# A change to a kernel

A Trainium2 kernel in raw Bass. Each change is traced through the code before it is run; then its result is given, and at the end why.

## The inputs

From the reference program:

~~~python
kernel_name = 'mk_gnn_ffn_d4_gnn_r16_f70b1a'
~~~

The reference program's inputs, by name, type and shape:

~~~text
x: float32 [3125, 256]
src: int32 [103125]
dst: int32 [103125]
edge_attr_64: float32 [103125, 64]
edge_type_8: int32 [103125]
edge_weight: float32 [103125]
node_type_4: int32 [3125]
L0_gnn_w: float32 [256, 256]
L0_gnn_b: float32 [256]
L0_ffn_sW1: float32 [256, 256]
L0_ffn_sb1: float32 [256]
L0_ffn_sW2: float32 [256, 128]
L0_ffn_sb2: float32 [128]
L0_ffn_sW3: float32 [128, 256]
L0_ffn_sb3: float32 [256]
L0_ffn_eW1: float32 [4, 256, 128]
L0_ffn_eb1: float32 [4, 128]
L0_ffn_eW2: float32 [4, 128, 64]
L0_ffn_eb2: float32 [4, 64]
L0_ffn_eW3: float32 [4, 64, 256]
L0_ffn_eb3: float32 [4, 256]
L0_ffn_gW: float32 [256, 4]
L0_ffn_gb: float32 [4]
L1_gnn_k_linears: float32 [4, 256, 256]
L1_gnn_q_linears: float32 [4, 256, 256]
L1_gnn_v_linears: float32 [4, 256, 256]
L1_gnn_a_linears: float32 [4, 256, 256]
L1_gnn_relation_att: float32 [8, 4, 64, 64]
L1_gnn_relation_msg: float32 [8, 4, 64, 64]
L1_gnn_relation_pri: float32 [8, 4]
L1_gnn_skip: float32 [4]
L1_ffn_gamma: float32 [256]
L1_ffn_beta: float32 [256]
L1_ffn_Wr: float32 [256, 8]
L1_ffn_br: float32 [8]
L1_ffn_W1: float32 [8, 256, 512]
L1_ffn_b1: float32 [8, 512]
L1_ffn_W2: float32 [8, 512, 256]
L1_ffn_b2: float32 [8, 256]
L2_gnn_Wq: float32 [256, 256]
L2_gnn_Wk: float32 [256, 256]
L2_gnn_Wv: float32 [256, 256]
L2_gnn_W1: float32 [64, 256]
L2_gnn_b1: float32 [256]
L2_gnn_W2: float32 [256, 8]
L2_gnn_b2: float32 [8]
L2_gnn_Wo: float32 [256, 256]
L2_gnn_bo: float32 [256]
L2_ffn_Wr: float32 [256, 8]
L2_ffn_br: float32 [8]
L2_ffn_ln_g: float32 [8, 256]
L2_ffn_ln_b: float32 [8, 256]
L2_ffn_W1: float32 [8, 256, 1024]
L2_ffn_b1: float32 [8, 1024]
L2_ffn_W2: float32 [8, 1024, 256]
L2_ffn_b2: float32 [8, 256]
L3_gnn_W: float32 [256, 256]
L3_gnn_a_src: float32 [256]
L3_gnn_a_dst: float32 [256]
L3_gnn_bias: float32 [256]
L3_ffn_Wr: float32 [256, 8]
L3_ffn_br: float32 [8]
L3_ffn_W1: float32 [8, 256, 256]
L3_ffn_b1: float32 [8, 256]
L3_ffn_g1: float32 [8, 256]
L3_ffn_be1: float32 [8, 256]
L3_ffn_m1: float32 [8, 256]
L3_ffn_v1: float32 [8, 256]
L3_ffn_W2: float32 [8, 256, 256]
L3_ffn_b2: float32 [8, 256]
L3_ffn_g2: float32 [8, 256]
L3_ffn_be2: float32 [8, 256]
L3_ffn_m2: float32 [8, 256]
L3_ffn_v2: float32 [8, 256]
L3_ffn_Wo: float32 [8, 256, 256]
L3_ffn_bo: float32 [8, 256]
~~~

## The kernel

This version passes the check below. Parts that the changes do not touch are left out, as marked.

~~~python
from contextlib import ExitStack
import numpy as np
import concourse.bass as bass
from concourse import mybir
F32 = mybir.dt.float32
BF16 = mybir.dt.bfloat16
I32 = mybir.dt.int32
ACT = mybir.ActivationFunctionType
ALU = mybir.AluOpType
AX = mybir.AxisListType
P = 128
NODES, EDGES, D = 3125, 103125, 256
KK = D // P
TILES = -(-NODES // P)
NPAD = TILES * P
# ... lines 16 to 18 left out
BATCH = 13
BATCHES = CHUNKS // BATCH
PAIRS = [(j, min(2, BATCH - j)) for j in range(0, BATCH, 2)]
UNROLL = 5
GROUP = UNROLL * P
HALF = GROUP // 2
BLOCK = 2 * P
# ... lines 26 to 28 left out
RUN = 2
SLOT_BATCH, SLOT_UNIT = 16, 8
SLOTS = 864
SLOT_BATCHES = SLOTS // SLOT_BATCH
# ... lines 33 to 36 left out
GATHERED = P + 1
RECORDS = 1 + EPAD + P
EDGE_ROWS = -(-CHUNKS // P)
class Kernel:
    def __init__(self, nc, a):
# ... lines 42 to 50 stand in the diff
        return Phase(self)
class Phase:
    def __init__(self, k):
# ... lines 54 to 64 left out
    def sb(self, name, shape, dt=F32):
        return self.stack.enter_context(self.nc.sbuf_tensor(self._name(name), shape, dt))
    def ps(self, name, shape, dt=F32):
        return self.stack.enter_context(self.nc.psum_tensor(self._name(name), shape, dt))
    def sem(self, name):
        s = self.nc.alloc_semaphore(self._name(name))
        self.sems.append(s)
        return s
class Chain:
    def __init__(self, eng, sem):
        self.eng, self.sem, self.n, self.base = eng, sem, 0, 0
    def __call__(self, ins):
        self.n += 1
        ins.then_inc(self.sem, 1)
        self.eng.wait_ge(self.sem, self.base + self.n)
def hot_by(eng, k, out, values, width):
    shape = [P, BATCH, width]
    return eng.tensor_tensor(out, k.lane_iota[:, 0:width].unsqueeze(1).to_broadcast(shape),
                             values.unsqueeze(2).to_broadcast(shape), ALU.is_equal)
def setup(k):
# ... lines 85 to 88 left out
    k.lane_iota = nc.alloc_sbuf_tensor("lane_iota", [P, P], F32)
    k.lane_col = nc.alloc_sbuf_tensor("lane_col", [P, 1], F32)
    places = SLOT_ROWS * P
    k.slot_rel = nc.dram_tensor("slot_rel", [1, places * P], BF16, kind="Internal").ap()
    k.slot_pens = [nc.dram_tensor(f"slot_pen_{n}", [1, places * P], F32, kind="Internal").ap()
                   for n in ("same", "first", "last")]
    k.batch_links = nc.dram_tensor("batch_links", [places // SLOT_BATCH, LINKS], F32, kind="Internal").ap()
    k.slot_starts = nc.dram_tensor("slot_starts", [1, places], I32, kind="Internal").ap()
    k.slot_src, k.slot_typed = (nc.dram_tensor(n, [P, SLOTS], I32, kind="Internal").ap() for n in ("slot_src", "slot_typed"))
# ... lines 98 to 106 left out
def edge_records(k, records):
    nc, a = k.nc, k.a
    R = EDGE_ROWS
    spans = [(r, r * P, min(P, CHUNKS - r * P)) for r in range(R)]
    with k.phase() as ph:
# ... lines 112 to 115 left out
        turned = [ph.ps(f"turned{r}", [P, 512]) for r in range(R)]
        type_in, loaded, made, typed = (ph.sem(n) for n in ("type_in", "loaded", "made", "typed"))
        full, filled, stored, padded = (ph.sem(n) for n in ("full", "filled", "stored", "padded"))
        with nc.Block() as block:
            @block.sync
            def _(sp):
# ... lines 122 to 127 left out
                sp.dma_start(records[0:1, :], outer[0:1, :]).then_inc(stored, 16)
                sp.dma_start(records[1 + EPAD:1 + EPAD + P, :], outer[:, :]).then_inc(stored, 16)
                sp.wait_ge(filled, 1)
                for r, c, m in spans:
                    rows = records[1 + c * P:1 + (c + m) * P, :].rearrange("(c e) f -> c (e f)", e=P)
                    sp.dma_start(rows, fields[0:m, r, :, :].rearrange("p e f -> p (e f)")).then_inc(stored, 16)
                sp.wait_ge(stored, 16 * (2 + R))
            @block.gpsimd
            def _(pool):
                pool.memset(outer[:, :], 0).then_inc(padded, 1)
                pool.wait_ge(padded, 1)
                pool.memset(outer[:, 1:2], NO_NODE).then_inc(padded, 1)
                pool.memset(fields[:, :, :, :], 0).then_inc(made, 1)
# ... lines 141 to 153 left out
            def _(pe):
                pe.wait_ge(typed, 1)
                for r, c, m in spans:
                    pe.transpose(turned[r][0:m, 0:P], etype_f[:, c:c + m], k.ident[:, :]).then_inc(full, 1)
def align_edges(k):
    nc, a = k.nc, k.a
    Q, T = SLOT_ROWS, TILES
# ... lines 161 to 166 left out
    with k.phase() as ph:
# ... lines 168 to 177 left out
        nodes = ph.sb("nodes", [P, Q, GATHERED])
# ... lines 179 to 185 left out
        turned = [ph.ps(f"turned{q}", [P, 512]) for q in range(4)]
        consts, counted, summed, chained = (ph.sem(n) for n in ("consts", "counted", "summed", "chained"))
# ... lines 188 to 190 left out
        with nc.Block() as block:
# ... lines 192 to 203 left out
            def _(dve):
# ... lines 205 to 266 left out
                B = SLOT_BATCH
# ... lines 268 to 321 left out
def clear_rows(eng, tables, zeros, cleared):
    per_dma, n = zeros.shape[1] // D, 0
    for table in tables:
        for at in range(0, table.shape[0], P * per_dma):
            rows = min(per_dma, (table.shape[0] - at) // P)
            eng.dma_start(table[at:at + P * rows, :].rearrange("(p r) d -> p (r d)", p=P), zeros[:, 0:rows * D]
                          ).then_inc(cleared, 16)
            n += 1
            eng.wait_ge(cleared, 16 * n)
# ... lines 331 to 338 left out
        self.res = ph.sb("edge_res", [P, 2, JOB])
# ... lines 340 to 344 left out
        self.stored = [ph.sem(f"edge_stored{u}") for u in range(2)]
# ... lines 346 to 358 left out
    def load(self, sp, b, u):
        for h in range(2):
            edges = bass.ds(b * (JOBS * JOB) + h * (2 * JOB), 2 * JOB)
            sp.dma_start(self.attr[h * 64:(h + 1) * 64, u, :], self.k.a["attr"][:, edges]).then_inc(self.attr_in[u], 16)
    def store(self, sp, b, u):
        sp.wait_ge(self.r_out, b + 2)
        for q in range(JOBS):
            edges = bass.ds(b * (JOBS * JOB) + q * JOB, JOB)
            sp.dma_start(self.k.edge_bias[:, edges], self.res[q * QUAD:q * QUAD + 8, u, :]).then_inc(self.stored[u], 16)
# ... lines 368 to 407 left out
        hot_lane = ph.sb("hot_lane", [P, 2, BATCH, P], BF16)
# ... lines 409 to 416 left out
        zeros, zeroed, cleared = ph.sb("zeros", [P, 8 * D]), ph.sem("zeroed"), ph.sem("cleared")
# ... lines 418 to 542 left out
        counted, aggregated, rooted, done = (ph.sem(n) for n in ("counted", "aggregated", "rooted", "done"))
# ... lines 544 to 549 left out
                def _(sp):
                    sp.dma_start(gb[:, 0, :], gamma.to_broadcast([P, D])).then_inc(loaded, 16)
                    sp.dma_start(gb[:, 1, :], beta.to_broadcast([P, D])).then_inc(loaded, 16)
# ... lines 553 to 578 left out
            def _(act):
                act.wait_ge(rooted, 1)
                act.activation(std[:, :], std[:, :], ACT.Sqrt).then_inc(rooted, 1)
                act.wait_ge(rooted, 4)
                for t in range(split_at, TILES):
                    act.activation(out[:, t, :], src[:, t, :], ACT.Identity, bias=shift[:, t:t + 1],
                                   scale=std[:, t:t + 1]).then_inc(done, 1)
def node_tiles(k, ph, src, width, load, rhs, evacuate, store=None, stores=0, xT=None, links=0,
               stage_width=None):
    nc = k.nc
    ring = ph.sb("tile_ring", [P, UNROLL, D])
# ... lines 590 to 592 left out
    turned = [ph.ps(f"turned{i}", [P, 512]) for i in range(8 - 3 * banks)]
# ... lines 594 to 597 left out
    stored = [ph.sem(f"stored{u}") for u in range(UNROLL)]
# ... lines 599 to 628 left out
            def _(pool):
                with pool.Fori(0, bodies) as i:
                    for u in range(UNROLL):
                        t = i * UNROLL + u
                        pool.wait_ge(ringT_full, t + 1)
                        pool.tensor_copy(xT[:, :, bass.ds(t * P, P)], ringT[:, u, :, :]).then_inc(kept, 1)
# ... lines 635 to 672 left out
SUM_COPIES = 5
# ... lines 674 to 682 left out
        lane = ph.sb("lane", [P, 1])
        before = ph.sb("before", [P, 2, BATCH])
        junk = ph.sb("junk", [P, BATCH, P])
        target = ph.sb("target", [P, 2, BATCH], I32)
# ... lines 687 to 693 left out
        consts = ph.sem("consts")
# ... lines 695 to 816 left out
        xn = ph.sb("xn", [P, TILES, D])
        normalize(k, k.x, xn)
        w = ph.sb("gcn_w", [P, KK, D])
        def load(sp, sem):
            sp.dma_start(w[:, :, :], a["L0_gnn_w"]).then_inc(sem, 16)
            return 16
        def evacuate(dve, t, product, stage, step):
            return dve.tensor_scalar(stage, product[:, 0, 0:D], k.dinv[:, bass.ds(t, 1)], None, ALU.mult)
        def store(sp, t, stage, sem):
            sp.dma_start(table[bass.ds(t * P, P), :], stage).then_inc(sem, 16)
# ... lines 827 to 830 left out
        parts = ph.sb("parts", [P, SUM_COPIES, TILES, D])
        bias = ph.sb("gcn_bias", [P, D])
        loaded, chained = ph.sem("loaded"), ph.sem("chained")
        GROUPS = TILES // UNROLL
# ... lines 835 to 837 left out
            def _(sp):
                sp.dma_start(bias[:, :], a["L0_gnn_b"].to_broadcast([P, D])).then_inc(loaded, 16)
                for g in range(GROUPS):
                    rows = slice(g * GROUP, (g + 1) * GROUP)
                    for m in range(SUM_COPIES):
                        sp.dma_start(parts[:, m, g * UNROLL:(g + 1) * UNROLL, :],
                                     copies[m][rows, :].rearrange("(t p) d -> p t d", p=P)).then_inc(parts_in[g], 16)
# ... lines 845 to 858 left out
def gate_weights(k, logits, gates, experts, kind, bias=None, chosen=None):
    nc = k.nc
    E = experts
    shape = [P, TILES, E]
# ... lines 863 to 869 left out
        loaded, consts, chained, exps, exp_in = (ph.sem(n) for n in ("loaded", "consts", "chained", "exps", "exp_in"))
# ... lines 871 to 873 left out
            def _(sp):
                sp.dma_start(br[:, :], bias.to_broadcast([P, E])).then_inc(loaded, 16)
            @block.gpsimd
            def _(pool):
                pool.memset(low[:, :, :], 1.0).then_inc(consts, 1)
                pool.wait_ge(consts, 1)
                pool.affine_select(out=low[:, :, :], in_=low[:, :, :], compare_op=ALU.is_gt, fill=0.0,
                                   base=0, pattern=[[1, E], [-1, E]], channel_multiplier=0).then_inc(consts, 1)
            @block.scalar
            def _(act):
                for n in range(n_exp):
                    act.wait_ge(exp_in, n + 1)
                    act.activation(work[:, :, :], work[:, :, :], ACT.Exp).then_inc(exps, 1)
# ... lines 887 to 945 left out
def mixture(k, xT, spec, weights, out_bias, act_func, bias, scale=None, gates=None):
# ... lines 947 to 949 left out
    SLOTS = 4 if J % 4 == 0 else 3
    slots = min(2, E)
    GROUPS = TILES // UNROLL
    with k.phase() as ph:
        w = ph.sb("expert_w", [P, slots, spec.columns])
        hidden = [ph.sb(f"hidden{l}", [P, -(-n // P), GROUP]) for l, n in enumerate(spec.dims[1:-1])]
        b_out = ph.sb("out_bias", [P, E, D])
# ... lines 957 to 959 left out
        units = [ph.ps(f"unit{i}", [P, 512]) for i in range(SLOTS)]
# ... lines 961 to 963 left out
        unit_full, unit_out, out_full, out_out, chained = (ph.sem(n) for n in (
# ... lines 965 to 975 left out
        with nc.Block() as block:
            @block.sync
            def _(sp):
                sp.dma_start(b_out[:, :, :], out_bias.rearrange("o (e d) -> o e d", e=E).to_broadcast([P, E, D])
                             ).then_inc(bias_in, 16)
                def load(e, s, pair):
                    sp.wait_ge(out_full, e * TILES)
                    sp.dma_start(w[:, s, :], weights[bass.ds(e, 1), :, :].rearrange("o p c -> (o p) c")
                                 ).then_inc(w_in[s], 16)
                experts(sp, load)
# ... lines 986 to 1009 left out
            def _(pe):
                pe.sem_inc(out_full, TILES)
                def expert(e, s, pair):
                    pe.wait_ge(w_in[s], pair * 16 + 16)
                    pe.sem_inc(started, 1)
                    def group(g, n):
                        for j in range(J):
# ... lines 1017 to 1020 left out
                            for kk in range(K):
                                rows = min(P, spec.dims[l] - kk * P)
# ... lines 1023 to 1032 left out
                        L = len(spec.dims) - 2
                        K = -(-spec.dims[L] // P)
                        for u in range(UNROLL):
                            pe.wait_ge(out_out, n * UNROLL + u)
                            for kk in range(K):
                                rows = min(P, spec.dims[L] - kk * P)
# ... lines 1039 to 1047 left out
            def _(dve):
                dve.sem_inc(out_out, 1)
                dve.wait_ge(bias_in, 16)
                def expert(e, s, pair):
                    def group(g, n):
                        for u in range(UNROLL):
# ... lines 1054 to 1056 left out
                            dve.wait_ge(out_out, n * UNROLL + (u + 1))
# ... lines 1058 to 1070 left out
                            ins.then_inc(out_out, 1)
                    groups(dve, e, group)
                experts(dve, expert)
class Dispatch:
    def __init__(self, k, ph, experts, hidden, affine):
        self.experts, self.hidden, self.affine = experts, hidden, affine
        self.blocks = (2 * NPAD + experts * (BLOCK - 1)) // BLOCK
        assert self.blocks % 2 == 0
        self.chunks = hidden // P
# ... lines 1080 to 1094 stand in the diff
        before_me, ones = ph.sb("before_me", [P, P]), ph.sb("ones", [P, P])
        block_no = ph.sb("block_no", [P, NB])
        rank, ends = ph.sb("rank", [P, E, TILES]), ph.sb("ends", [P, E, TILES + 1])
        blocks, block_end, first = (ph.sb(n, [P, E]) for n in ("blocks", "block_end", "first"))
        blocks_i = ph.sb("blocks_i", [P, E], I32)
# ... lines 1100 to 1129 stand in the diff
                    step(dve.tensor_tensor_scan(ends[:, e, 1:TILES + 1], ones[:, 0:TILES], tiles_ps[:, :, e], 0.0,
                                                ALU.mult, ALU.add))
                step(dve.tensor_tensor(rank[:, :, :], ends[:, :, 0:TILES], lanes_ps[:, :, :].rearrange("p t e -> p e t"),
                                       ALU.add))
                step(dve.tensor_scalar(blocks[:, :], ends[:, :, TILES], float(BLOCK - 1), None, ALU.add))
# ... lines 1135 to 1139 left out
                step(dve.scalar_tensor_tensor(rank[:, :, :], first[:, :].unsqueeze(2).to_broadcast([P, E, TILES]),
                                              float(BLOCK), rank[:, :, :], ALU.mult, ALU.add))
                took = chosen[:, :, :].rearrange("p t e -> p e t")
                step(dve.tensor_scalar(work[:, :, :], took, -1.0, -float(2 ** 20), ALU.add, ALU.mult))
                step(dve.tensor_tensor(work[:, :, :], work[:, :, :], rank[:, :, :], ALU.add))
# ... lines 1145 to 1151 stand in the diff
                    step(dve.tensor_tensor(work[:, :, :], work[:, :, :], gates[:, :, :].rearrange("p t e -> p e t"), ALU.mult))
                    step(dve.tensor_reduce(d.gates[:, n, :], work[:, :, :].rearrange(by_tile), AX.X, ALU.add))
                step(dve.tensor_tensor(passed[:, :, :], block_no[:, :].unsqueeze(2).to_broadcast([P, NB, E]),
                                       block_end[:, :].unsqueeze(1).to_broadcast([P, NB, E]), ALU.is_ge))
# ... lines 1156 to 1162 stand in the diff
    with k.phase() as ph:
        w1, w2 = ph.sb("first_part", [P, 2, d.columns]), ph.sb("second_part", [P, E, C * D])
        b2 = ph.sb("out_bias", [P, E, D])
        rows = ph.sb("rows", [P, 2, 2, D])
        xT = ph.sb("xT", [P, KK, BLOCK])
        hid = ph.sb("hidden", [P, C, BLOCK])
        res = ph.sb("results", [P, 2, 2, D])
        t_ps = ph.ps("turned", [P, KK, BLOCK])
        units = [ph.ps(f"unit{n}", [P, 512]) for n in range(UNITS)]
        outs = [ph.ps(f"out{h}", [P, 512]) for h in range(2)]
        w1_in = [ph.sem(f"first_part_in{u}") for u in range(2)]
        rows_in = [ph.sem(f"rows_in{u}") for u in range(2)]
# ... lines 1175 to 1181 stand in the diff
        def blocks(eng, body):
            with eng.Fori(0, NB // 2 - 1) as i:
                for u in range(2):
                    body(i * 2 + u, u, i, True)
            for u in range(2):
                body(NB - 2 + u, u, NB // 2 - 1, u == 0)
        with nc.Block() as block:
            @block.sync
            def _(sp):
# ... lines 1191 to 1198 stand in the diff
                sp.dma_start(b2[:, :, :], out_bias.rearrange("o (e d) -> o e d", e=E).to_broadcast([P, E, D])
# ... lines 1200 to 1228 stand in the diff
                                               k.ident[:, :])
                    ins.then_inc(turned, 1)
                def compute(s, u, turn, more):
                    pe.wait_ge(xT_full, s + 1)
                    pe.wait_ge(w1_in[u], turn * 16 + 16)
# ... lines 1234 to 1244 left out
                    for h in range(2):
                        pe.wait_ge(out_out, s * 2 + (h + 1))
# ... lines 1247 to 1253 left out
            def _(act):
                act.sem_inc(unit_out, UNITS - 1)
                def hidden(s, u, turn, more):
                    act.wait_ge(out_full, s * 2 + 4)
                    for c in range(C):
                        act.wait_ge(unit_full, s * C + (c + 1))
                        act.activation(hid[:, c, :], units[c % UNITS][:, 0:BLOCK], ACT.Gelu,
                                       bias=w1[:, u, d.bias_at + c:d.bias_at + c + 1]).then_inc(unit_out, 1)
                blocks(act, hidden)
            @block.vector
            def _(dve):
                reg = dve.alloc_register(ph._name("expert"))
                dve.sem_inc(out_out, 2)
                dve.wait_ge(w2_in, 16 * (1 + E))
                def keep_rows(s, u, turn):
                    dve.wait_ge(turned, s + 1)
# ... lines 1270 to 1272 left out
                    dve.wait_ge(w1_in[u], turn * 16 + 16)
                    for kk in range(KK):
                        at = d.affine_at + 2 * kk
                        ins = dve.tensor_scalar(xT[:, kk, :], t_ps[:, kk, :], w1[:, u, at:at + 1], w1[:, u, at + 1:at + 2],
                                                ALU.mult, ALU.add)
                    ins.then_inc(xT_full, 1)
# ... lines 1279 to 1285 stand in the diff
                        dve.tensor_tensor(res[:, u, h, :], outs[h][:, 0:D], b2[:, bass.ds(e, 1), :].rearrange("p o d -> p (o d)"),
                                          ALU.add).then_inc(out_out, 1)
                keep_rows(0, 0, 0)
                blocks(dve, results)
def combine_visits(k, d):
    GROUPS = TILES // UNROLL
    with k.phase() as ph:
        got = ph.sb("got", [P, 2, TILES, D])
# ... lines 1294 to 1311 stand in the diff
                        for t in range(g * UNROLL, (g + 1) * UNROLL):
                            xt = k.x[:, t, :]
                            dve.scalar_tensor_tensor(xt, got[:, n, t, :], d.gates[:, n, t:t + 1], xt, ALU.mult, ALU.add
                                                     ).then_inc(added, 1)
# ... lines 1316 to 1323 stand in the diff
        wr = ph.sb("router", [P, KK, experts])
        def load(sp, sem):
            sp.dma_start(wr[:, :, :], router).then_inc(sem, 16)
            return 16
        def evacuate(dve, t, product, stage, step):
            return dve.tensor_copy(logits[:, bass.ds(t, 1), :], product[:, 0, 0:experts])
        node_tiles(k, ph, xn, experts, load, wr, evacuate, xT=xT)
# ... lines 1331 to 1335 left out
            def _(sp):
                for dst, src in pairs:
                    sp.dma_start(dst, src).then_inc(loaded, 16)
                sp.wait_ge(loaded, 16 * len(pairs))
def attention_pass(k, table, qs, heads, sums, bias=None):
    nc = k.nc
    H, B, HD, NB, U = heads, SLOT_BATCH, D // heads, SLOT_BATCHES, SLOT_UNIT
    W, R, E = H * (HD + 1), B * H, U * P
    GROUPS, HALF_U = B // RUN, U // 2
# ... lines 1345 to 1349 left out
    with k.phase() as ph:
        staged = ph.sb("index_staged", [P, 2, B], I32)
        rows = ph.sb("rows", [P, 4, U, 2 * D])
# ... lines 1353 to 1372 left out
        rows_in = [[ph.sem(f"rows_in{n}_{h}") for h in range(2)] for n in range(4)]
# ... lines 1374 to 1384 left out
        cleared, turning, loading = ph.sem("cleared"), ph.sem("turning"), ph.sem("loading")
# ... lines 1386 to 1402 left out
        with nc.Block() as block:
            @block.sync
            def _(sp):
# ... lines 1406 to 1419 left out
                def load_pens(t):
# ... lines 1421 to 1423 left out
                    for pen, pens in zip((same, in_first, in_last), k.slot_pens):
                        per_head = pens[:, bass.ds(b * (2 * E), 2 * E)].rearrange("o (j e) -> (o j) e", j=B)
                        sp.dma_start(pen[0:R, 0:P], per_head.unsqueeze(1).to_broadcast([B, H, P])).then_inc(pens_in, 16)
# ... lines 1427 to 1430 left out
                def load(t, first, left):
                    after, second = later(t, 1), later(t, 2)
                    if left > 1:
                        load_rel(second, 0)
                        load_rel(second, 1)
                    if left:
                        load_pens(after)
                    if left > 1 and bias is not None:
                        load_bias(second)
# ... lines 1440 to 1450 left out
            def _(pool):
                def gather(t, first, left):
# ... lines 1453 to 1652 left out
            def _(dve):
# ... lines 1654 to 1761 left out
                def batch(t, first, left):
                    before, after, second = later(t, -1), later(t, 1), later(t, 2)
# ... lines 1764 to 1824 left out
                dve.wait_ge(added, NB * GROUPS + 2)
def normalized_sums(k, sums, heads, out):
    HD = D // heads
# ... lines 1828 to 1831 left out
            def _(dve):
                step = Chain(dve, chained)
                step(dve.tensor_scalar(share[:, :, :], sums[:, :, :, HD], 0.5, None, ALU.max))
                step(dve.reciprocal(share[:, :, :], share[:, :, :]))
                for t in range(TILES):
                    ins = dve.tensor_tensor(out[:, t, :].rearrange("p (h d) -> p h d", h=heads), sums[:, t, :, 0:HD],
                                            share[:, t, :].unsqueeze(2).to_broadcast([P, heads, HD]), ALU.mult)
                step(ins)
def typed_tables(k, xn, kinds, qs, table):
    nc, a = k.nc, k.a
    HD = D // L1_HEADS
    R4 = RELS // 2
    PAIR = 2 * P
    TURNS = (TILES + 1) // 2
    with k.phase() as ph:
# ... lines 1847 to 1853 stand in the diff
        kvT = ph.sb("kvT", [P, 2, KK, PAIR])
        stage = ph.sb("stage", [P, 2, RELS, 2, D])
        rest = ph.sb("rest", [P, 2, D])
        m_ps = [ph.ps(f"masked{kk}", [P, TYPES, P]) for kk in range(KK)]
        kv_ps, q_ps = ph.ps("kv", [P, 2, KK, PAIR]), ph.ps("q", [P, 2, D])
        r_ps = [ph.ps(f"related{i}", [P, R4, P]) for i in range(3)]
        loaded, zeroed, blocked = ph.sem("loaded"), ph.sem("zeroed"), ph.sem("blocked")
# ... lines 1861 to 1863 left out
        stored, chained = [ph.sem(f"stored{h}") for h in range(2)], ph.sem("chained")
# ... lines 1865 to 1871 left out
        with nc.Block() as block:
            @block.sync
            def _(sp):
                sp.dma_start(weights[:, :, :, :, :], a["L1_gnn_w"]).then_inc(loaded, 16)
                sp.dma_start(pri[:, :, :], a["L1_gnn_pri"]).then_inc(loaded, 16)
                sp.wait_ge(zeroed, 1)
                for n, name in enumerate(("L1_gnn_att", "L1_gnn_msg")):
                    for h in range(2):
                        at = slice(h * HD, (h + 1) * HD)
                        for o in range(KK):
                            sp.dma_start(blocks[at, n, o, :, at], a[name][at, o, :, :]).then_inc(blocked, 16)
                def store(t, more):
                    for h in range(2):
                        for n in range(2):
                            sp.wait_ge(outs[n], t * J + (h + 1) * (J // 2))
                        sp.dma_start(table.rearrange("(n r) d -> n (r d)", r=RELS)[bass.ds(t * PAIR + h * P, P), :],
                                     stage[:, h, :, :, :].rearrange("p r n d -> p (r n d)")).then_inc(stored[h], 16)
                pairs(sp, store)
                for h in range(2):
                    sp.wait_ge(stored[h], 16 * TURNS)
            @block.gpsimd
# ... lines 1893 to 1901 stand in the diff
                    act.activation(ring[:, :, :], xn[:, bass.ds(t * 2, 2), :], ACT.Copy).then_inc(ring_full, 1)
                def empty(t):
# ... lines 1904 to 1907 left out
                def pair(t, more):
# ... lines 1909 to 1917 left out
                    for j in range(0, 2 * J, 2):
                        h, _, o, rels = job(j)
                        if j % J == 0:
                            act.wait_ge(stored[h], t * 16)
# ... lines 1922 to 1924 left out
                act.wait_ge(zeroed, 2)
# ... lines 1926 to 1929 left out
            def _(dve):
# ... lines 1931 to 1937 left out
                def mask(t):
                    shape = [P, 2 * TYPES, P]
# ... lines 1940 to 1943 left out
                def pair(t, more):
# ... lines 1945 to 1951 left out
                    for j in range(1, 2 * J, 2):
                        h, _, o, rels = job(j)
                        if j % J == 1:
                            dve.wait_ge(stored[h], t * 16)
# ... lines 1956 to 2003 left out
def layer1_gnn(k):
    nc, a = k.nc, k.a
    H, HD = L1_HEADS, D // L1_HEADS
    table = nc.dram_tensor("l1_kv", [RELS * (TILES + 1) * P, 2 * D], F32, kind="Internal").ap()
    with k.phase() as ph:
# ... lines 2009 to 2016 left out
                def _(sp):
                    sp.dma_start(types[:, :], a["type_lanes"]).then_inc(loaded, 16)
                    sp.dma_start(skip[:, :], a["L1_gnn_skip"].to_broadcast([P, TYPES])).then_inc(loaded, 16)
                @block.scalar
                def _(act):
                    act.wait_ge(loaded, 32)
                    act.activation(skip[:, :], skip[:, :], ACT.Sigmoid).then_inc(squashed, 1)
# ... lines 2024 to 2036 left out
        with k.phase() as inner:
            xn = inner.sb("xn", [P, TILES + 1, D])
# ... lines 2039 to 2044 left out
        def load(sp, sem):
            for y in range(TYPES):
                sp.dma_start(wa[:, :, y * D:(y + 1) * D], a["L1_gnn_wa"][:, y, :, :]).then_inc(sem, 16)
            return 16 * TYPES
# ... lines 2049 to 2058 left out
def layer2_gnn(k):
    nc, a = k.nc, k.a
    H = 8
    HD = D // H
    table = nc.dram_tensor("l2_kv", [NPAD, 2 * D], F32, kind="Internal").ap()
# ... lines 2064 to 2069 left out
                xn = middle.sb("xn", [P, TILES, D])
                normalize(k, k.x, xn)
                w, rest = middle.sb("kvq_w", [P, KK, 3 * D]), middle.sb("rest", [P, D])
                def load(sp, sem):
                    sp.dma_start(w[:, :, :], a["L2_gnn_kvq"]).then_inc(sem, 16)
                    sp.dma_start(k.slot_index[:, :], k.slot_src).then_inc(sem, 16)
                    sp.dma_start(k.slot_start[0:1, :], k.slot_starts[:, 0:SLOTS]).then_inc(sem, 16)
                    return 48
# ... lines 2078 to 2087 left out
                def store(sp, t, stage, sem):
                    sp.dma_start(table[bass.ds(t * P, P), :], stage[:, 0:2 * D]).then_inc(sem, 16)
# ... lines 2090 to 2095 left out
        def load(sp, sem):
            sp.dma_start(wo[:, :, :], a["L2_gnn_Wo"]).then_inc(sem, 16)
            sp.dma_start(bo[:, :], a["L2_gnn_bo"].to_broadcast([P, D])).then_inc(sem, 16)
            return 32
# ... lines 2100 to 2105 left out
NODE_COLS = 5
def gat_pass(k, table, dst_scores, sums):
    nc = k.nc
    B, NB, U = SLOT_BATCH, SLOT_BATCHES, SLOT_UNIT
    ROW, W, E = D + 2, D + 3, U * P
    GROUPS, HALF_U = B // RUN, U // 2
# ... lines 2112 to 2114 left out
        nodes, rest = ph.sb("nodes", [P, TILES, NODE_COLS], BF16), ph.sb("rest", [P, TILES])
        staged = ph.sb("index_staged", [P, 2, B], I32)
        rows = ph.sb("rows", [P, 4, U, ROW])
# ... lines 2118 to 2136 left out
        rows_in = [[ph.sem(f"rows_in{n}_{h}") for h in range(2)] for n in range(4)]
# ... lines 2138 to 2147 left out
        cleared, splits, turning, loading = ph.sem("cleared"), ph.sem("splits"), ph.sem("turning"), ph.sem("loading")
# ... lines 2149 to 2183 left out
                def load(t, first, left):
                    if left > 1:
                        load_rel(later(t, 2), 0)
                        load_rel(later(t, 2), 1)
                    if left:
                        load_pens(later(t, 1))
# ... lines 2190 to 2515 left out
            xn, numbers = middle.sb("xn", [P, TILES, D]), middle.sb("numbers", [P, TILES])
# ... lines 2517 to 2521 left out
                numbered = inner.sem("numbered")
                with nc.Block() as block:
                    @block.gpsimd
                    def _(pool):
                        pool.iota(numbers[:, :], [[P, TILES]], base=0, channel_multiplier=1,
                                  allow_small_or_imprecise_dtypes=True).then_inc(numbered, 1)
                        pool.wait_ge(numbered, 1)
                    @block.tensor
                    def _(pe):
                        for kk in range(KK):
                            for o in range(KK):
                                ins = pe.matmul(ps[:, 2 * kk:2 * kk + 2], wo[:, o, kk * P:(kk + 1) * P], att[:, o, :],
                                                start=o == 0, stop=o == KK - 1)
                        ins.then_inc(folded, 1)
                    @block.vector
                    def _(dve):
                        dve.wait_ge(folded, 1)
                        for kk in range(KK):
                            dve.tensor_copy(wt[:, kk, D:D + 2], ps[:, 2 * kk:2 * kk + 2])
                        dve.tensor_tensor(k.x[:, :, :], k.x[:, :, :], xn[:, :, :], ALU.add).then_inc(copied, 1)
                        dve.wait_ge(copied, 1)
            def load(sp, sem):
                return 0
# ... lines 2545 to 2549 left out
            def store(sp, t, stage, sem):
                sp.dma_start(htab[bass.ds(t * P, P), :], stage).then_inc(sem, 16)
# ... lines 2552 to 2560 left out
                def _(sp):
                    sp.dma_start(bias[:, :], a["L3_gnn_bias"].to_broadcast([P, D])).then_inc(loaded, 16)
# ... lines 2563 to 2585 left out
        xT, gates, logits = ph.sb("xT", [P, KK, NPAD]), ph.sb("gates", [P, TILES, 4]), ph.sb("logits", [P, TILES, 4])
        with k.phase() as inner:
            xn = inner.sb("xn", [P, TILES, D])
# ... lines 2589 to 2598 left out
        xn, gates, chosen, logits = (ph.sb("xn", [P, TILES, D]), ph.sb("gates", [P, TILES, E]),
                                     ph.sb("chosen", [P, TILES, E]), ph.sb("logits", [P, TILES, E]))
        normalize(k, k.x, xn)
        normalize(k, xn, xn, gamma=a["L1_ffn_gamma"], beta=a["L1_ffn_beta"])
# ... lines 2603 to 2608 left out
        xn, gates, chosen, logits = (ph.sb("xn", [P, TILES, D]), ph.sb("gates", [P, TILES, E]),
                                     ph.sb("chosen", [P, TILES, E]), ph.sb("logits", [P, TILES, E]))
# ... lines 2611 to 2619 left out
        xT, gates, logits = ph.sb("xT", [P, KK, NPAD]), ph.sb("gates", [P, TILES, E]), ph.sb("logits", [P, TILES, E])
        with k.phase() as inner:
            xn = inner.sb("xn", [P, TILES, D])
# ... lines 2623 to 2641 left out
                def _(act):
                    act.wait_ge(rooted, 1)
                    act.activation(v[:, :, :], v[:, :, :], ACT.Sqrt).then_inc(rooted, 1)
# ... lines 2645 to 2655 left out
        stored = ph.sem("stored")
        with nc.Block() as block:
            @block.sync
            def _(sp):
                full = NODES // P
                sp.dma_start(out[0:full * P, :].rearrange("(t p) d -> p t d", p=P), k.x[:, 0:full, :]
                             ).then_inc(stored, 16)
                sp.dma_start(out[full * P:NODES, :], k.x[0:NODES - full * P, full, :]).then_inc(stored, 16)
                sp.wait_ge(stored, 32)
def lay_out(i):
    o = {}
    def padded(a, rows, fill=0):
# ... lines 2668 to 2693 left out
        return np.ascontiguousarray(np.concatenate(cols, axis=2))
# ... lines 2695 to 2702 left out
        return np.ascontiguousarray(np.concatenate(cols, axis=2))
# ... lines 2704 to 2736 left out
        parts = [packed(w), columns(b).transpose(1, 0, 2)]
# ... lines 2738 to 2740 left out
        return np.ascontiguousarray(np.concatenate(parts, axis=2))
# ... lines 2742 to 2763 left out
~~~

## The check

Each version is built for the chip and then run in the instruction-level simulator with its race detector on. The run must end, and the outputs must be finite and agree with the reference within bounds. A version can fail by a data race, a semaphore race, a deadlock, NaN or inf, wrong values, a read of memory that it has not written, or a refusal by the build. The simulator fills memory that was never written with NaN and refuses most reads of bytes that still belong to an earlier tile.

## Change 1, to the kernel above

~~~diff
--- before.py
+++ after.py
@@ -42,9 +42,6 @@
         self.nc, self.a = nc, a
         self.uid = 0
         self.gcn_rows = nc.dram_tensor("gcn_rows", [NWIN, D], F32, kind="Internal").ap()
-        self.routed_layers = 0
-        self.slot_rows = [nc.dram_tensor(f"slot_rows{n}", [(2 * NPAD + 8 * (BLOCK - 1)) // BLOCK * BLOCK, D], F32,
-                                         kind="Internal").ap() for n in range(2)]
         self.gcn_sums = [nc.dram_tensor(f"gcn_sums{m}", [NWIN, D], F32, kind="Internal").ap() for m in range(SUM_COPIES)]
         self.edge_bias = nc.dram_tensor("edge_bias", [8, EPAD + P], F32, kind="Internal").ap()
     def phase(self):
@@ -1080,15 +1077,14 @@
         self.bias_at = KK * hidden
         self.affine_at = self.bias_at + self.chunks
         self.columns = self.affine_at + (2 * KK if affine else 0)
+        self.units = self.blocks * 2
         k.uid += 1
-        self.rows = k.slot_rows[k.routed_layers]
-        k.routed_layers += 1
-        assert self.rows.shape[0] == self.blocks * BLOCK
-        self.results = k.nc.dram_tensor(f"slot_results_{k.uid}", [self.blocks * BLOCK, D], F32, kind="Internal").ap()
-        self.slots = ph.sb("slots", [P, 2, TILES], I32)
+        self.nodes = k.nc.dram_tensor(f"routed_nodes_{k.uid}", [NPAD, D], F32, kind="Internal").ap()
+        self.visits = k.nc.dram_tensor(f"visits_{k.uid}", [2 * NPAD + self.units * P, D], F32, kind="Internal").ap()
+        self.source, self.target = (ph.sb(n, [P, self.units], I32) for n in ("slot_source", "slot_target"))
         self.gates = ph.sb("slot_gates", [P, 2, TILES])
         self.block_expert = ph.sb("block_expert", [P, self.blocks], I32)
-def assign_slots(k, d, chosen, gates):
+def assign_slots(k, d, xn, chosen, gates):
     nc = k.nc
     E, NB = d.experts, d.blocks
     with k.phase() as ph:
@@ -1100,30 +1096,53 @@
         work, slot = ph.sb("work", [P, E, TILES]), ph.sb("slot", [P, 2, TILES])
         passed = ph.sb("passed", [P, NB, E])
         number = ph.sb("number", [P, NB])
+        V, NU, HALVES = 2 * TILES, d.units, 32.0
+        slot_i, unit_i = ph.sb("slot_i", [P, V], I32), ph.sb("unit_i", [P, V], I32)
+        unit, lane, visit = (ph.sb(n, [P, V]) for n in ("unit", "lane", "visit"))
+        hot_lane, by_unit = ph.sb("hot_lane", [P, V, P], BF16), ph.sb("by_unit", [P, V, 2, NU], BF16)
+        second, empty, node, unused = (ph.sb(n, [P, NU]) for n in ("second", "empty", "node", "unused"))
         lanes_ps, tiles_ps = (ph.ps(n, [P, TILES, E]) for n in ("lanes_before", "tile_totals"))
+        inverse_ps = ph.ps("inverse", [P, 512])
         consts, counted, chained = ph.sem("consts"), ph.sem("counted"), ph.sem("chained")
+        by_unit_full, hot_lane_full, inverse_full = (ph.sem(n) for n in ("by_unit_full", "hot_lane_full", "inverse_full"))
+        nodes_stored = ph.sem("nodes_stored")
         with nc.Block() as block:
+            @block.sync
+            def _(sp):
+                sp.dma_start(d.nodes.rearrange("(t p) d -> p t d", p=P), xn[:, :, :]).then_inc(nodes_stored, 16)
+                sp.wait_ge(nodes_stored, 16)
             @block.gpsimd
             def _(pool):
                 pool.memset(ones[:, :], 1.0).then_inc(consts, 1)
                 pool.memset(before_me[:, :], 1.0).then_inc(consts, 1)
                 pool.iota(block_no[:, :], [[1, NB]], base=0, channel_multiplier=0,
                           allow_small_or_imprecise_dtypes=True).then_inc(consts, 1)
-                pool.wait_ge(consts, 3)
+                pool.iota(visit[:, :].rearrange("p (n t) -> p n t", n=2), [[int(HALVES), 2], [1, TILES]], base=1,
+                          channel_multiplier=0, allow_small_or_imprecise_dtypes=True).then_inc(consts, 1)
+                pool.iota(unused[:, :], [[P, NU]], base=2 * NPAD + P, channel_multiplier=1,
+                          allow_small_or_imprecise_dtypes=True).then_inc(consts, 1)
+                pool.wait_ge(consts, 5)
                 pool.affine_select(out=before_me[:, :], in_=before_me[:, :], compare_op=ALU.is_gt, fill=0.0,
                                    base=0, pattern=[[1, P]], channel_multiplier=-1).then_inc(consts, 1)
             @block.tensor
             def _(pe):
-                pe.wait_ge(consts, 4)
+                pe.wait_ge(consts, 6)
                 flat = chosen[:, :, :].rearrange("p t e -> p (t e)")
                 pe.matmul(lanes_ps[:, :, :].rearrange("p t e -> p (t e)"), before_me[:, :], flat, start=True, stop=True)
                 pe.matmul(tiles_ps[:, :, :].rearrange("p t e -> p (t e)"), ones[:, :], flat, start=True, stop=True
                           ).then_inc(counted, 1)
+                pe.wait_ge(by_unit_full, 2)
+                for n in range(2):
+                    pe.wait_ge(hot_lane_full, n + 1)
+                    for v in range(n * TILES, (n + 1) * TILES):
+                        ins = pe.matmul(inverse_ps[:, 0:2 * NU], hot_lane[:, v, :],
+                                        by_unit[:, v, :, :].rearrange("p c u -> p (c u)"), start=v == 0, stop=v == V - 1)
+                ins.then_inc(inverse_full, 1)
             @block.vector
             def _(dve):
                 step = Chain(dve, chained)
                 by_tile = "p e t -> p t e"
-                dve.wait_ge(consts, 4)
+                dve.wait_ge(consts, 6)
                 step(dve.memset(ends[:, :, :], 0.0))
                 dve.wait_ge(counted, 1)
                 for e in range(E):
@@ -1145,7 +1164,24 @@
                 step(dve.tensor_reduce(slot[:, 0, :], work[:, :, :].rearrange(by_tile), AX.X, ALU.min))
                 step(dve.tensor_tensor(work[:, :, :], rank[:, :, :], took, ALU.mult))
                 step(dve.tensor_reduce(slot[:, 1, :], work[:, :, :].rearrange(by_tile), AX.X, ALU.max))
-                step(dve.tensor_copy(d.slots[:, :, :], slot[:, :, :]))
+                flat_slot = slot[:, :, :].rearrange("p n t -> p (n t)")
+                step(dve.tensor_copy(slot_i[:, :], flat_slot))
+                step(dve.tensor_scalar(unit_i[:, :], slot_i[:, :], 7, None, ALU.logical_shift_right))
+                step(dve.tensor_copy(unit[:, :], unit_i[:, :]))
+                step(dve.scalar_tensor_tensor(lane[:, :], unit[:, :], -float(P), flat_slot, ALU.mult, ALU.add))
+                units_shape = [P, V, NU]
+                step(dve.tensor_tensor(by_unit[:, :, 0, :], k.lane_iota[:, 0:NU].unsqueeze(1).to_broadcast(units_shape),
+                                       unit[:, :].unsqueeze(2).to_broadcast(units_shape), ALU.is_equal))
+                step(dve.tensor_tensor(by_unit[:, :, 1, :], by_unit[:, :, 0, :],
+                                       visit[:, :].unsqueeze(2).to_broadcast(units_shape), ALU.mult))
+                step(dve.tensor_scalar(by_unit[:, :, 0, :], by_unit[:, :, 0, :], k.lane_col[:, 0:1], None, ALU.mult))
+                dve.sem_inc(by_unit_full, 2)
+                lanes_shape = [P, TILES, P]
+                for n in range(2):
+                    of = slice(n * TILES, (n + 1) * TILES)
+                    dve.tensor_tensor(hot_lane[:, of, :], k.lane_iota[:, :].unsqueeze(1).to_broadcast(lanes_shape),
+                                      lane[:, of].unsqueeze(2).to_broadcast(lanes_shape), ALU.is_equal
+                                      ).then_inc(hot_lane_full, 1)
                 for n in range(2):
                     step(dve.tensor_tensor(work[:, :, :], rank[:, :, :],
                                            slot[:, n, :].unsqueeze(1).to_broadcast([P, E, TILES]), ALU.is_equal))
@@ -1156,7 +1192,18 @@
                 step(dve.tensor_reduce(number[:, :], passed[:, :, :], AX.X, ALU.add))
                 step(dve.tensor_scalar(number[:, :], number[:, :], float(E - 1), None, ALU.min))
                 step(dve.tensor_copy(d.block_expert[:, :], number[:, :]))
-def expert_blocks(k, d, xn, first_part, second_part, out_bias):
+                dve.wait_ge(inverse_full, 1)
+                lane_of, visit_of = inverse_ps[:, 0:NU], inverse_ps[:, NU:2 * NU]
+                step(dve.tensor_scalar(second[:, :], visit_of, HALVES, None, ALU.is_gt))
+                step(dve.tensor_scalar(empty[:, :], visit_of, 0.5, None, ALU.is_lt))
+                step(dve.scalar_tensor_tensor(node[:, :], second[:, :], -HALVES, visit_of, ALU.mult, ALU.add))
+                step(dve.tensor_scalar(node[:, :], node[:, :], -1.0, float(P), ALU.add, ALU.mult))
+                step(dve.tensor_tensor(node[:, :], node[:, :], lane_of, ALU.add))
+                step(dve.tensor_scalar(d.source[:, :], node[:, :], 0.0, None, ALU.max))
+                step(dve.scalar_tensor_tensor(node[:, :], second[:, :], float(NPAD), node[:, :], ALU.mult, ALU.add))
+                step(dve.tensor_tensor(empty[:, :], empty[:, :], unused[:, :], ALU.mult))
+                step(dve.tensor_tensor(d.target[:, :], node[:, :], empty[:, :], ALU.add))
+def expert_blocks(k, d, first_part, second_part, out_bias):
     nc = k.nc
     E, C, H, NB = d.experts, d.chunks, d.hidden, d.blocks
     UNITS = 4
@@ -1175,7 +1222,6 @@
         stored = [ph.sem(f"stored{u}") for u in range(2)]
         w2_in, turned, xT_full = ph.sem("second_part_in"), ph.sem("turned"), ph.sem("xT_full")
         unit_full, unit_out, out_full, out_out = (ph.sem(n) for n in ("unit_full", "unit_out", "out_full", "out_out"))
-        storing, moved = ph.sem("storing"), ph.sem("rows_moved")
         def expert_of(eng, reg, s):
             eng.reg_load(reg, d.block_expert[0:1, bass.ds(s, 1)])
             return nc.snap(reg, min_val=0, max_val=E - 1)
@@ -1191,8 +1237,6 @@
                 reg = sp.alloc_register(ph._name("expert"))
                 def load(s, u, turn, more):
                     sp.wait_ge(out_full, s * 2 + 2)
-                    sp.dma_start(rows[:, u, :, :], d.rows[bass.ds(s * BLOCK, BLOCK), :].rearrange("(h p) d -> p h d", p=P)
-                                 ).then_inc(rows_in[u], 16)
                     e = expert_of(sp, reg, s)
                     sp.dma_start(w1[:, u, :], first_part[bass.ds(e, 1), :, :].rearrange("o p c -> (o p) c")
                                  ).then_inc(w1_in[u], 16)
@@ -1200,29 +1244,37 @@
                              ).then_inc(w2_in, 16)
                 for e in range(E):
                     sp.dma_start(w2[:, e, :], second_part[e, :, :]).then_inc(w2_in, 16)
-                sp.wait_ge(moved, 16 * 2 * TILES)
                 blocks(sp, load)
             @block.gpsimd
             def _(pool):
-                for t in range(TILES):
-                    for n in range(2):
+                def gather(s):
+                    if s > 1:
+                        pool.wait_ge(turned, s - 1)
+                    for h in range(2):
                         pool.indirect_dma_start(
-                            out=d.rows, out_offset=bass.IndirectOffsetOnAxis(ap=d.slots[:, n, t:t + 1], axis=0),
-                            in_=xn[:, t, :], in_offset=None).then_inc(moved, 16)
-                def store(s, u, turn, more):
-                    pool.wait_ge(out_out, s * 2 + 4)
-                    pool.sem_inc(storing, 1)
-                    pool.dma_start(d.results[bass.ds(s * BLOCK, BLOCK), :].rearrange("(h p) d -> p h d", p=P),
-                                   res[:, u, :, :]).then_inc(stored[u], 16)
-                blocks(pool, store)
+                            out=rows[:, s % 2, h, :], out_offset=None, in_=d.nodes,
+                            in_offset=bass.IndirectOffsetOnAxis(ap=d.source[:, s * 2 + h:s * 2 + h + 1], axis=0)
+                        ).then_inc(rows_in[s % 2], 16)
+                def scatter(s):
+                    for h in range(2):
+                        pool.wait_ge(out_out, s * 2 + (h + 3))
+                        pool.indirect_dma_start(
+                            out=d.visits, out_offset=bass.IndirectOffsetOnAxis(ap=d.target[:, s * 2 + h:s * 2 + h + 1], axis=0),
+                            in_=res[:, s % 2, h, :], in_offset=None).then_inc(stored[s % 2], 16)
+                for s in range(2):
+                    gather(s)
+                for s in range(NB):
+                    if s + 2 < NB:
+                        gather(s + 2)
+                    scatter(s)
                 for u in range(2):
-                    pool.wait_ge(stored[u], 16 * (NB // 2))
+                    pool.wait_ge(stored[u], 32 * (NB // 2))
             @block.tensor
             def _(pe):
                 reg = pe.alloc_register(ph._name("expert"))
                 pe.sem_inc(out_full, 4)
                 def turn_rows(s, u, turn):
-                    pe.wait_ge(rows_in[u], turn * 16 + 16)
+                    pe.wait_ge(rows_in[u], turn * 32 + 32)
                     for kk in range(KK):
                         for h in range(2):
                             ins = pe.transpose(t_ps[:, kk, h * P:(h + 1) * P], rows[:, u, h, kk * P:(kk + 1) * P],
@@ -1279,7 +1331,7 @@
                 def results(s, u, turn, more):
                     if more:
                         keep_rows(s + 1, 1 - u, turn + u)
-                    dve.wait_ge(stored[u], turn * 16)
+                    dve.wait_ge(stored[u], turn * 32)
                     e = expert_of(dve, reg, s)
                     for h in range(2):
                         dve.wait_ge(out_full, s * 2 + (h + 5))
@@ -1294,18 +1346,21 @@
         got_in = [ph.sem(f"got_in{g}") for g in range(GROUPS)]
         added = ph.sem("added")
         with k.nc.Block() as block:
-            @block.gpsimd
-            def _(pool):
-                for t in range(TILES):
-                    for n in range(2):
-                        pool.indirect_dma_start(
-                            out=got[:, n, t, :], out_offset=None, in_=d.results,
-                            in_offset=bass.IndirectOffsetOnAxis(ap=d.slots[:, n, t:t + 1], axis=0)
-                        ).then_inc(got_in[t // UNROLL], 16)
+            def load(eng, n):
+                for g in range(GROUPS):
+                    rows = d.visits[n * NPAD + g * GROUP:n * NPAD + (g + 1) * GROUP, :]
+                    eng.dma_start(got[:, n, g * UNROLL:(g + 1) * UNROLL, :], rows.rearrange("(t p) d -> p t d", p=P)
+                                  ).then_inc(got_in[g], 16)
+            @block.sync
+            def _(sp):
+                load(sp, 0)
+            @block.scalar
+            def _(act):
+                load(act, 1)
             @block.vector
             def _(dve):
                 for g in range(GROUPS):
-                    dve.wait_ge(got_in[g], 16 * 2 * UNROLL)
+                    dve.wait_ge(got_in[g], 16 * 2)
                     for n in range(2):
                         if n == 1:
                             dve.wait_ge(added, (2 * g + 1) * UNROLL)
@@ -1316,8 +1371,8 @@
 def sparse_mixture(k, xn, chosen, gates, experts, hidden, parts, out_bias, affine):
     with k.phase() as ph:
         d = Dispatch(k, ph, experts, hidden, affine)
-        assign_slots(k, d, chosen, gates)
-        expert_blocks(k, d, xn, parts[0], parts[1], out_bias)
+        assign_slots(k, d, xn, chosen, gates)
+        expert_blocks(k, d, parts[0], parts[1], out_bias)
         combine_visits(k, d)
 def routed(k, xn, xT, router, experts, logits):
     with k.phase() as ph:
@@ -1847,7 +1902,6 @@
         weights = ph.sb("typed_w", [P, 3, TYPES, KK, D])
         blocks = ph.sb("relation_blocks", [P, 2, KK, RELS, P])
         pri = ph.sb("pri", [P, KK, RELS])
-        zeros, cleared = ph.sb("zeros", [P, 2 * D]), ph.sem("cleared")
         ring = ph.sb("tile_ring", [P, 2, D])
         diag = ph.sb("diag", [P, 2, TYPES, P])
         masked = ph.sb("masked", [P, KK, TYPES, PAIR])
@@ -1893,9 +1947,7 @@
             def _(pool):
                 pool.memset(blocks[:, :, :, :, :], 0.0).then_inc(zeroed, 1)
                 pool.memset(xn[:, TILES, :], 0.0).then_inc(zeroed, 1)
-                pool.memset(zeros[:, :], 0.0).then_inc(zeroed, 1)
-                pool.wait_ge(zeroed, 3)
-                clear_rows(pool, k.slot_rows, zeros, cleared)
+                pool.wait_ge(zeroed, 2)
             @block.scalar
             def _(act):
                 def fetch(t):
~~~

### Trace

1. Hunks in order.
 - `Kernel.__init__`: `slot_rows` and `routed_layers` go.
 - `Dispatch`: `slots` becomes `units`, DRAM `nodes` and `visits`, and SBUF `source` and `target`, [P, units] I32.
 - `assign_slots`: new SBUF tiles, PSUM `inverse_ps`, semaphores `by_unit_full`, `hot_lane_full`, `inverse_full` and `nodes_stored`, a sync store, two iotas (`consts` 4 to 6), 50 matmuls, and vector steps.
 - `expert_blocks`: `storing` and `moved` go. Rows now come by gather on gpsimd, results leave by scatter, and `rows_in` and `stored` count 32 per block.
 - `combine_visits`: plain loads on sync and scalar, `got_in` counts 32.
 - `sparse_mixture`: arguments only.
 - `typed_tables`: `zeros` and `clear_rows` go, `zeroed` ends at 2.

2. Sizes. TILES = 25, NPAD = 3200. The removed assertion compared against 8 experts, so blocks = (6400 + 2040)//256 = 32, units NU = 64, V = 50. `hot_lane` is 50·128·2 = 12800 B, `by_unit` is 50·2·64·2 = 12800 B, and the small tiles are about 2 KB. `Dispatch` grows by 312 B. The totals around them depend on left-out lines, but `expert_blocks` in the same scope holds eight experts of `w2`, so the assignment phase is unlikely to be the peak.

3. Pool constants: two memsets and three iotas give `consts` = 5, `pool.wait_ge(consts, 5)` precedes the affine_select, and its increment makes 6. PE and vector both wait for 6. `visit` = 32n + t + 1, so 1..25 and 33..57. `unused` = 6528 + 128u + p, at most 14719. All are exact in fp32, and `visit` is exact in bf16.

4. Is the inverse arithmetic right? A slot, say 300, gives unit 300 >> 7 = 2 and lane 300 − 256 = 44. `by_unit[:, :, 0, :]` is the one-hot; plane 1 is made from it times `visit` before plane 0 is multiplied by `lane_col`. The lane numbers reach at most 127, exact in bf16. Is `lane_col` the partition number? Its filling is left out; its name and shape fit. The matmul sums, over nodes p and visits v, hot_lane[p,v,lane]·by_unit[p,v,u], so each filled slot gets one lane and one visit number. Products accumulate in FP32.

5. Can two visits land on one slot? `slot[:,0]` is a minimum and `slot[:,1]` a maximum over chosen experts. With one chosen expert they coincide and both visits add into the same sums. The capacity 2·NPAD, the old scatter of both visits for every tile, and the triangular `low` for ties all indicate two distinct experts per node, padding included. An unchosen node would formerly have received a slot near 2^20.

6. Decode. Visit 33: `second` = 1, node = 1, then (1 − 1)·128 = 0, plus the lane. Target = 3200 + lane. Visit 25 gives 24·128 + lane ≤ 3199. An empty slot gives −128; source is max(−128, 0) = 0; target is −128 + 6528 + 128u + p = 6400 + 128u + p, at most 14591, and `visits` has 6400 + 8192 = 14592 rows. Targets are unique, so the warning about repeated scatter indices does not apply. Every read of `nodes` hits a stored row, so the clearing of `slot_rows` is no longer needed.

7. Operand legality. Each vector instruction here takes one PSUM tensor at most (`visit_of` or `lane_of`), as the Trainium skill's PSUM page requires. Shift on int32 with immediate 7 is a raw-bit operation, exact for small slots. `hot_lane` and `by_unit` are both BF16, so the matmul pair matches. GpSimd touches only SBUF.

8. Does `inverse_ps` stay in one bank? It is [P, 512], one bank by size, and the matmul writes 512 B. `lanes_ps` and `tiles_ps` take 800 B each before it. If the allocator packed without alignment, the output would span bytes 1600 to 2112 and cross a bank. The printed lines do not show placement, and the Trainium skill does not say how the builder places it. This remains an uncertainty, not a finding.

9. PE and vector order. Each `step` waits for its own completion, so at `dve.sem_inc(by_unit_full, 2)` both planes are finished. The hot-lane halves carry `hot_lane_full` on the producing instruction; the vector queue is strict FIFO, so 1 means half 0. The vector reads of `lanes_ps` and `tiles_ps` finished before `by_unit_full`, so even a shared bank has no concurrent reader. Reads of `inverse_ps` follow `dve.wait_ge(inverse_full, 1)`, incremented by the fiftieth matmul, and matmuls complete in program order.

10. `nodes` is written and `sp.wait_ge(nodes_stored, 16)` holds before the block ends. Gathers occur in the next block.

11. Gather loop. gather(0) and gather(1) use fresh halves. Iteration 0: gather(2) waits `turned` ≥ 1, meaning block 0 was transposed out of half 0. Middle, s = 15: gather(17) waits `turned` ≥ 16, so block 15 in half 1 is done. Last gather, 31, waits for 30. PE waits `rows_in[u]` ≥ 32·turn + 32, two full gathers. The next two on that semaphore cannot start until that wait passed and the transposes ended, so the count cannot be met early.

12. Could this block forever? gather(s+2) needs turn_rows(s), whose rows were issued two gathers earlier. scatter(s) needs results(s), which needs keep_rows(s+1) and rows from gather(s+1), issued in iteration s−1. Nothing waits on a later pool instruction.

13. Scatter. `out_out` starts at 2; scatter(0) waits 3 for h=0 and 4 for h=1, each just after its `res` half is written. scatter(31) waits 65 and 66 = 2 + 64. The vector engine waits `stored[u]` ≥ 32·turn before rewriting: block 2 waits 32, both scatters of block 0. The end waits 32·16 = 512, sixteen blocks of two scatters, so `visits` is complete before the next block.

14. Removed waits. Sync's `moved` wait ordered the row scatter against row loads, both gone. The old row load also waited `out_full`, protecting `rows`; `turned` now does that. `w1` keeps `sp.wait_ge(out_full, s * 2 + 2)`. A `storing` wait in unprinted unchanged lines would break, but none is printed.

15. Combine. Group g reads visits rows n·3200 + 640g onward, matching target n·3200 + 128t + p. Sync and scalar each add 16 to `got_in[g]`; the vector wait of 32 is the full total, so no partial count passes. All 6400 visit rows have been written by step 6.

16. `typed_tables`: sync waits `zeroed` 1 for `blocks`, scalar waits 2, and the two remaining memsets supply both in order. No printed line waits for 3.

17. Weighing. No step reaches a failure. The riskiest new access is the gather into `rows[:, s % 2, h, :]` while PE may still read it, closed by `pool.wait_ge(turned, s - 1)`. The residual risk is PSUM placement in step 8 and unprinted lines. The forecast is that the version will pass.

Verdict before the run: it passes the check (chance of passing: 80 in 100).

### Result

The version passed the check.

## Why change 1 passed

A near version failed with a data race:

~~~text
RaceCondition: Single-core race (core 0)
WRITE(visits_539) without proper synchronization with prior op WRITE(visits_539) that updates stored0_595 to 48, but this WRITE only waited on stored0_595 >= 32 since its last clear or decrement (11114 increments before that are not counted). Both are SDMA packets (numbered per (queue, engine) ring, over the whole run, in the order their producers registered them): prior is packets on SWDGE queue 0 (qPoolDynamic) engines 14,15 (#1714 on engine 0); current is packets on SWDGE queue 0 (qPoolDynamic) engines 0,1,2,3,4,5,6,7,8,9,10,11,12,13,14,15 (#1715 on engine 0): the two DMAs spray these bytes [cut]
[cut]
~~~

From that version to this one:

~~~diff
--- before.py
+++ after.py
@@ -1081,5 +1081,5 @@
         k.uid += 1
         self.nodes = k.nc.dram_tensor(f"routed_nodes_{k.uid}", [NPAD, D], F32, kind="Internal").ap()
-        self.visits = k.nc.dram_tensor(f"visits_{k.uid}", [2 * NPAD + P, D], F32, kind="Internal").ap()
+        self.visits = k.nc.dram_tensor(f"visits_{k.uid}", [2 * NPAD + self.units * P, D], F32, kind="Internal").ap()
         self.source, self.target = (ph.sb(n, [P, self.units], I32) for n in ("slot_source", "slot_target"))
         self.gates = ph.sb("slot_gates", [P, 2, TILES])
@@ -1101,5 +1101,5 @@
         unit, lane, visit = (ph.sb(n, [P, V]) for n in ("unit", "lane", "visit"))
         hot_lane, by_unit = ph.sb("hot_lane", [P, V, P], BF16), ph.sb("by_unit", [P, V, 2, NU], BF16)
-        second, empty, node = (ph.sb(n, [P, NU]) for n in ("second", "empty", "node"))
+        second, empty, node, unused = (ph.sb(n, [P, NU]) for n in ("second", "empty", "node", "unused"))
         lanes_ps, tiles_ps = (ph.ps(n, [P, TILES, E]) for n in ("lanes_before", "tile_totals"))
         inverse_ps = ph.ps("inverse", [P, 512])
@@ -1120,10 +1120,12 @@
                 pool.iota(visit[:, :].rearrange("p (n t) -> p n t", n=2), [[int(HALVES), 2], [1, TILES]], base=1,
                           channel_multiplier=0, allow_small_or_imprecise_dtypes=True).then_inc(consts, 1)
-                pool.wait_ge(consts, 4)
+                pool.iota(unused[:, :], [[P, NU]], base=2 * NPAD + P, channel_multiplier=1,
+                          allow_small_or_imprecise_dtypes=True).then_inc(consts, 1)
+                pool.wait_ge(consts, 5)
                 pool.affine_select(out=before_me[:, :], in_=before_me[:, :], compare_op=ALU.is_gt, fill=0.0,
                                    base=0, pattern=[[1, P]], channel_multiplier=-1).then_inc(consts, 1)
             @block.tensor
             def _(pe):
-                pe.wait_ge(consts, 5)
+                pe.wait_ge(consts, 6)
                 flat = chosen[:, :, :].rearrange("p t e -> p (t e)")
                 pe.matmul(lanes_ps[:, :, :].rearrange("p t e -> p (t e)"), before_me[:, :], flat, start=True, stop=True)
@@ -1141,5 +1143,5 @@
                 step = Chain(dve, chained)
                 by_tile = "p e t -> p t e"
-                dve.wait_ge(consts, 5)
+                dve.wait_ge(consts, 6)
                 step(dve.memset(ends[:, :, :], 0.0))
                 dve.wait_ge(counted, 1)
@@ -1200,5 +1202,6 @@
                 step(dve.tensor_scalar(d.source[:, :], node[:, :], 0.0, None, ALU.max))
                 step(dve.scalar_tensor_tensor(node[:, :], second[:, :], float(NPAD), node[:, :], ALU.mult, ALU.add))
-                step(dve.scalar_tensor_tensor(d.target[:, :], empty[:, :], float(2 * NPAD + P), node[:, :], ALU.mult, ALU.add))
+                step(dve.tensor_tensor(empty[:, :], empty[:, :], unused[:, :], ALU.mult))
+                step(dve.tensor_tensor(d.target[:, :], node[:, :], empty[:, :], ALU.add))
 def expert_blocks(k, d, first_part, second_part, out_bias):
     nc = k.nc
~~~

The easiest place to break was the target of empty slots. A slot that no visit fills sums to 0, so `node` becomes (0 − 1)·128 = −128. In the near version `float(2 * NPAD + P)` lifts that by 6528, so every empty slot on every partition and unit names row 6400, and scatters with nothing ordering them write the same row.

The message shows this: a WRITE to `visits_539` follows one that takes `stored0` to 48, having waited only for 32. With 16 per scatter and 32 per block, 48 is the first half of block 2. The second write is likely that block's other half, the next packet on the ring; the message does not name the instruction.

The passing version adds `unused` = 6528 + 128u + p, so the target is 6400 + 128u + p. It runs from 6400 to 14591, inside `2 * NPAD + self.units * P` = 14592 rows, one row per slot. The two scatters of a block still have no order between them; disjoint rows make that harmless.

The rule comes from the message. The Trainium skill's DMA page adds that nothing orders DMAs across the 16 engines. `combine_visits` reads only rows below 6400, so wrong output from the near version on a chip looks unlikely (not run).

The trace in hindsight. The forecast was right. Step 6 decided it: targets 6400 to 14591, one row per empty slot, against 14592 rows. It tied uniqueness to repeated indices within one scatter; the near run shows uniqueness between scatters was needed too, and "Targets are unique" covers both. The last step named the gather into `rows` as the riskiest access; the neighbouring run points to the scatter targets. Recounted and sound: 32 blocks, 64 units, waits 65 and 66, final `stored` 512, `got_in` 32. Steps 4 and 5 rested on left-out lines for `lane_col` and the choice of two experts, and step 8 left PSUM placement open; the pass settles these for the simulator on the tested inputs only.

To carry over. When a scatter replaces an ordered store, work out the target of the unused slots as well as the filled ones, and check that no two scatters without an order between them name the same row, even a row nobody reads.
